# A change to a kernel

A Trainium2 kernel in raw Bass. Each change is traced through the code before it is run; then its result is given, and at the end why.

## The inputs

The reference program's inputs, by name, type and shape:

~~~text
x: float32 [4096, 128]
adj: float32 [4096, 4096]
L0_gnn_x2: float32 [4096, 128]
L0_gnn_eps1: float32 [1]
L0_gnn_eps2: float32 [1]
L0_gnn_W1: float32 [3, 128, 128]
L0_gnn_b1: float32 [3, 128]
L0_gnn_W2: float32 [3, 128, 128]
L0_gnn_b2: float32 [3, 128]
L0_gnn_Wm: float32 [128, 256]
L0_gnn_bm: float32 [128]
L0_ffn_sW1: float32 [128, 128]
L0_ffn_sb1: float32 [128]
L0_ffn_sW2: float32 [128, 128]
L0_ffn_sb2: float32 [128]
L0_ffn_sW3: float32 [128, 128]
L0_ffn_sb3: float32 [128]
L0_ffn_eW1: float32 [4, 128, 128]
L0_ffn_eb1: float32 [4, 128]
L0_ffn_eW2: float32 [4, 128, 64]
L0_ffn_eb2: float32 [4, 64]
L0_ffn_eW3: float32 [4, 64, 128]
L0_ffn_eb3: float32 [4, 128]
L0_ffn_gW: float32 [128, 4]
L0_ffn_gb: float32 [4]
~~~

## The kernel

This version passes the check below. Parts that the changes do not touch are left out, as marked.

~~~python
from contextlib import ExitStack
import concourse.bass as bass
from concourse import mybir
F32 = mybir.dt.float32
F32R = mybir.dt.float32r
ALU = mybir.AluOpType
ACT = mybir.ActivationFunctionType
AX_X = mybir.AxisListType.X
P = 128
T = 4
ROWS = T * P
NEXP = 4
EH = 64
TOPK = 2
LAYERS = 3
CW = 2
RAW_RING = 8
SPLIT_RING = 4
PIECE_RING = 6
LN_EPS = 1e-5
WROWS = 3 * NEXP
W_MERGE = 2 * LAYERS
W_SHARED = W_MERGE + 2
W_EXP1 = W_SHARED + 3
W_EXP3 = W_EXP1 + NEXP
W_GATE = W_EXP3 + NEXP // 2
W_COLS = W_GATE * P + NEXP
B_SH = 2 * LAYERS
B_EXP1 = B_SH + 2
B_EXP2 = B_EXP1 + NEXP
B_MERGE = B_EXP2 + NEXP // 2
B_OUT = B_MERGE + 1
B_COLS = B_OUT + 1
C_ID = 0
C_SEL = P
# ... lines 36 to 38 left out
STAGES = (
    ("conv", 0, 0), ("conv", 1, 2), ("conv", 2, 4), ("merge", 0, 6), ("tokens", 0, 7),
    ("normalise", 0, 7), ("features", 0, 9), ("logits", 0, 10), ("gate", 0, 10),
    ("mlp", 0, 10), ("exp", 0, 10), ("mlp", 1, 10),
    ("softmax", 0, 10), ("exp", 1, 10), ("top2", 0, 10), ("mlp", 2, 11), ("mlp", 3, 11),
# ... lines 44 to 70 stand in the diff
    CCOLS = CW * ROWS
    XG = NODES // T
    WPIECES = -(-W_COLS // ROWS)
    pieces = sorted([(2 * g, k, g) for g in range(XG) for k in ("a x2", "b x")]
# ... lines 75 to 81 left out
    with ExitStack() as ctx:
        def sb(name, shape, dt=F32):
            return ctx.enter_context(nc.sbuf_tensor(name, shape, dt))
        def sem(name):
            return ctx.enter_context(nc.semaphore(name))
        z_hi = sb("z_hi", [P, NODES, 2 * P], F32R)
        z_lo = sb("z_lo", [P, NODES, 2 * P], F32R)
        adj_raw = sb("adj_raw", [P, RAW_RING, CCOLS])
# ... lines 90 to 94 left out
        w_exp2 = sb("w_exp2", [P, NEXP * EH])
        act_hi = sb("act_hi", [P, 4, ROWS], F32R)
        act_lo = sb("act_lo", [P, 4, ROWS], F32R)
        work = sb("work", [P, 9, ROWS])
        whole = [work[:, 4 + k, :] for k in range(3)]
        ztmp = work[:, 7:9, :]
        x1, ln_x1 = work[:, 7, :], work[:, 8, :]
# ... lines 102 to 107 stand in the diff
        bbc = sb("bbc", [P, NEXP + 2])
        brow = sb("brow", [WROWS, P])
        brow_hi = sb("brow_hi", [WROWS, P], F32R)
        brow_lo = sb("brow_lo", [WROWS, P])
        brow_ext = sb("brow_ext", [WROWS, P], F32R)
        scale = sb("scale", [P, 2])
# ... lines 114 to 119 left out
        waiter = sb("waiter", [P, 2])
        warm = sb("warm", [P, 2])
        freed = sb("freed", [P, 1])
        gl = sb("gl", [P, T, NEXP])
        gm = sb("gm", [P, 4, T])
# ... lines 125 to 129 left out
        rank = sb("rank", [P, T, NEXP])
        gw = sb("gw", [P, T, NEXP])
        gw_hi = sb("gw_hi", [P, T, NEXP], F32R)
        w_ext = sb("w_ext", [P, T, WROWS])
# ... lines 134 to 149 stand in the diff
        y_free, stored, last_stored = sem("y_free"), sem("stored"), sem("last_stored")
        adj_hi_ready, adj_lo_ready, adj_used = sem("adj_hi_ready"), sem("adj_lo_ready"), sem("adj_used")
        z_hi_ready, z_lo_ready = sem("z_hi_ready"), sem("z_lo_ready")
        x2_hi, x2_lo, w_hi_ready, w_lo_ready = sem("x2_hi"), sem("x2_lo"), sem("w_hi_ready"), sem("w_lo_ready")
        ln_part, ln_stats, rstd_step, rstd_ready, ln_done = (
# ... lines 155 to 157 left out
        agg_half_done, agg_hi, agg_lo = sem("agg_half_done"), sem("agg_hi"), sem("agg_lo")
        conv_mm, conv_hi, conv_lo = sem("conv_mm"), sem("conv_hi"), sem("conv_lo")
        conv_whole = [sem("conv_whole_act"), sem("conv_whole_dve")]
        merge_mm, x1_ready, tokens_mm = sem("merge_mm"), sem("x1_ready"), sem("tokens_mm")
        lnT_mm, lnT_hi, lnT_lo = sem("lnT_mm"), sem("lnT_hi"), sem("lnT_lo")
        logits_mm, logits_step, gate_step, gate_exp, gate_ready = (
            sem("logits_mm"), sem("logits_step"), sem("gate_step"), sem("gate_exp"), sem("gate_ready"))
        wT_mm, wT_ready, spread_mm = sem("wT_mm"), sem("wT_ready"), sem("spread_mm")
        mlp_mm, mlp_h = sem("mlp_mm"), sem("mlp_h")
# ... lines 167 to 172 stand in the diff
            return w[:, k * P:(k + 1) * P]
        def tile_cols(t):
            return slice(t * P, (t + 1) * P)
        def weight_cols(k):
            return k * ROWS, min(W_COLS, (k + 1) * ROWS)
        def piece_source(i):
            _, kind, k = pieces[i]
# ... lines 180 to 183 left out
            return slice(T * g, T * g + T)
        def by_tile(ap):
            return ap.rearrange("p (t f) -> p t f", f=P)
        def spread(ap, part):
# ... lines 188 to 193 stand in the diff
            def load_chunk(b, c):
                if not (peeled(b) and c < RAW_RING):
                    sp.wait_ge(adj_hi_ready, b * CHUNKS + (c + 1 - RAW_RING))
                    sp.wait_ge(adj_lo_ready, b * CHUNKS + (c + 1 - RAW_RING))
# ... lines 198 to 200 left out
            def load_xres(n):
                sp.wait_ge(agg_lo, n * 2 + 1)
                sp.dma_start(xres[:], xT[:, bass.ds(n * ROWS, ROWS)]).then_inc(xres_landed, 16)
# ... lines 204 to 212 left out
            sp.dma_start(w_exp2[:], w_exp2_in).then_inc(const_landed, 16)
            for c in range(4, CHUNKS):
                load_chunk(0, c)
            with sp.Fori(1, NB) as b:
                for c in range(CHUNKS):
# ... lines 218 to 227 stand in the diff
        @block.gpsimd
        def _(pool):
            nc.gpsimd.memset(eps[:], LN_EPS).then_inc(y_free, 1)
            nc.gpsimd.memset(mhalf[:], -0.5).then_inc(eps_ready, 1)
            pool.wait_ge(y_free, 1)
            pool.wait_ge(eps_ready, 1)
            def inverse_std(k, slot, ts):
                pool.wait_ge(ln_stats, k)
                nc.gpsimd.tensor_tensor(var[:, slot, ts], mv[:, slot, ts, 1], eps[:, ts], ALU.add
                                        ).then_inc(rstd_step, 1)
                pool.wait_ge(rstd_step, k)
                nc.gpsimd.tensor_tensor(rstd[:, slot, ts], var[:, slot, ts], mhalf[:, ts], ALU.pow
                                        ).then_inc(rstd_ready, 1)
# ... lines 241 to 248 left out
                                                ).then_inc(w_lo_ready, 1)
            with pool.Fori(0, NB - 1) as n:
                inverse_std(n + (XG + 1), 0, slice(0, T))
                pool.wait_ge(out_ready, n + 1)
# ... lines 253 to 261 stand in the diff
                _, old, k = pieces[i - PIECE_RING]
                act.wait_ge({"x": ln_done, "x2": x2_lo, "w": w_lo_ready}[old], k + 1)
                if old != "x":
                    act.wait_ge({"x2": x2_hi, "w": w_hi_ready}[old], k + 1)
                src = piece_source(i)
                act.dma_start(work[:, i % PIECE_RING, 0:src.shape[1]], src).then_inc(piece_landed[i % PIECE_RING], 16)
            def split_piece(i):
                _, kind, k = pieces[i]
# ... lines 270 to 287 left out
            def aggregated(n):
                for v in range(2):
                    if v == 0:
                        act.wait_ge(agg_half_done, n + 1)
                    else:
                        act.wait_ge(adj_used, n * CHUNKS + CHUNKS)
                    nc.scalar.activation(act_hi[:, v, :], agg[v], ACT.Copy, scale=scale[:, v:v + 1]
                                         ).then_inc(agg_hi, 1)
# ... lines 296 to 302 stand in the diff
                        nc.scalar.activation(whole[0][:, part.cols], ps(part, CONV_BANK[s][0]), ACT.Relu,
                                             bias=bias).then_inc(conv_whole[0], 1)
            def features(part):
                act.wait_ge(lnT_mm, part.count(1, 0))
                nc.scalar.activation(act_hi[:, 3, part.cols], ps(part, FEATURES_BANK), ACT.Copy).then_inc(lnT_hi, 1)
            def mlp(part, j):
                b = (B_SH, B_EXP1, B_EXP1 + 1, B_EXP1 + 2, B_EXP1 + 3, B_SH + 1, B_EXP2, B_EXP2 + 1)[j]
                dst = (whole[0], work[:, 0, :], work[:, 1, :], work[:, 2, :], work[:, 3, :], whole[0],
                       whole[1], whole[2])[j]
                act.wait_ge(mlp_mm, part.count(8, j))
                if j in (0, 5):
                    nc.scalar.activation(act_hi[:, 0, part.cols], ps(part, MLP_BANK[j]), ACT.Relu,
                                         bias=bcol[:, b:b + 1]).then_inc(shared_hi, 1)
# ... lines 316 to 325 stand in the diff
                    conv(part, k)
                if name == "features":
                    features(part)
                if name == "mlp":
                    mlp(part, k)
                if name == "exp":
                    exponential(part, k)
                if name == "rows":
                    rows(part)
# ... lines 335 to 356 left out
            with act.Fori(1, NB) as b:
                for c in range(CHUNKS + LEAD):
                    if c < CHUNKS:
                        split_chunk(b, c)
                    if c == LEAD - 1:
                        aggregated(b - 1)
# ... lines 363 to 372 stand in the diff
                i = nth["x2"][g]
                dve.wait_ge(x2_hi, g + 1)
                nc.vector.tensor_tensor(z_lo[:, node_group(g), P:2 * P], by_tile(work[:, i % PIECE_RING, :]),
# ... lines 376 to 382 left out
            def moments(k, slot, src, tiles):
                for t in tiles:
                    last = nc.vector.bn_stats(stats[:, slot, t, :], src[:, tile_cols(t)])
                last.then_inc(ln_part, 1)
                dve.wait_ge(ln_part, k)
                nc.vector.tensor_copy(waiter[:, 0:1], stats[:, slot, tiles[-1], 0:1])
                for t in tiles:
                    last = nc.vector.bn_aggr(mv[:, slot, t, :], stats[:, slot, t, :])
                last.then_inc(ln_stats, 1)
            def normalise(k, slot, src, dst, tiles):
                dve.wait_ge(rstd_ready, k)
                for t in tiles:
                    last = nc.vector.tensor_scalar(dst[:, tile_cols(t)], src[:, tile_cols(t)],
                                                   mv[:, slot, t, 0:1], rstd[:, slot, t:t + 1],
                                                   ALU.subtract, ALU.mult)
                last.then_inc(ln_done, 1)
# ... lines 399 to 407 left out
            def aggregated(n):
                for v in range(2):
                    dve.wait_ge(agg_hi, n * 2 + (v + 1))
                    nc.vector.scalar_tensor_tensor(out=act_lo[:, v, :], in0=agg[v], scalar=scale[:, v:v + 1],
                                                   in1=act_hi[:, v, :].bitcast(F32), op0=ALU.mult,
                                                   op1=ALU.subtract).then_inc(agg_lo, 1)
            def conv(part, s):
                for v in range(2):
# ... lines 416 to 422 stand in the diff
                        dve.wait_ge(conv_whole[1], part.count(3, s))
                    nc.vector.tensor_tensor(act_lo[:, v, part.cols], whole[v][:, part.cols],
                                            act_hi[:, v, part.cols].bitcast(F32), ALU.subtract
                                            ).then_inc(conv_lo, 1)
            def merge(part):
                dve.wait_ge(merge_mm, part.count(1, 0))
                dve.wait_ge(xres_landed, part.n * 16 + 16)
                nc.vector.scalar_tensor_tensor(out=x1[:, part.cols], in0=ps(part, MERGE_BANK),
# ... lines 431 to 443 stand in the diff
                                        act_hi[:, 3, part.cols].bitcast(F32), ALU.subtract).then_inc(lnT_lo, 1)
            def mlp(part, j):
                if 1 <= j <= NEXP:
                    return
                dve.wait_ge(mlp_h, part.count(8, j))
                if j in (0, 5):
                    src, slot, signal = whole[0][:, part.cols], 0, shared_lo
# ... lines 451 to 457 stand in the diff
                    dve.wait_ge(pair_hi, part.count(2, q))
                nc.vector.tensor_tensor(act_lo[:, slot, part.cols], src, act_hi[:, slot, part.cols].bitcast(F32),
                                        ALU.subtract).then_inc(signal, 1)
            def logits(part):
                ts = part.ts
                dve.wait_ge(logits_mm, part.count(1, 0))
# ... lines 464 to 483 stand in the diff
                dve.wait_ge(gate_step, step(2))
                nc.vector.tensor_tensor(gates[:, ts], ge[:, ts], spread(gm[:, 2], part), ALU.mult
                                        ).then_inc(gate_step, 1)
                dve.wait_ge(gate_step, step(3))
                nc.vector.tensor_reduce(gm[:, 3, ts], gates[:, ts], AX_X, ALU.max).then_inc(gate_step, 1)
# ... lines 489 to 497 stand in the diff
                nc.vector.tensor_tensor(ties[:, ts], other, mine, ALU.is_equal).then_inc(gate_step, 1)
                nc.vector.tensor_tensor(beats[:, ts], other, mine, ALU.is_gt).then_inc(gate_step, 1)
                dve.wait_ge(gate_step, step(2))
                nc.vector.tensor_tensor(ties[:, ts], ties[:, ts],
                                        lower.unsqueeze(1).to_broadcast([P, w, NEXP, NEXP]),
                                        ALU.mult).then_inc(gate_step, 1)
                dve.wait_ge(gate_step, step(3))
                nc.vector.tensor_tensor(beats[:, ts], beats[:, ts], ties[:, ts], ALU.add).then_inc(gate_step, 1)
# ... lines 506 to 512 stand in the diff
                nc.vector.tensor_reduce(gm[:, 1, ts], gw[:, ts], AX_X, ALU.add).then_inc(gate_step, 1)
# ... lines 514 to 521 stand in the diff
                for k in range(2):
                    nc.vector.tensor_copy(w_ext[:, ts, k * NEXP:(k + 1) * NEXP], gw_hi[:, ts].bitcast(F32))
                nc.vector.tensor_tensor(w_ext[:, ts, 2 * NEXP:3 * NEXP], gw[:, ts], gw_hi[:, ts].bitcast(F32),
                                        ALU.subtract).then_inc(gate_ready, 1)
# ... lines 526 to 531 left out
            def stage(part, name, k):
                if name == "conv":
                    conv(part, k)
                if name == "merge":
                    merge(part)
                if name == "tokens":
                    tokens(part)
                if name == "normalise":
                    normalise_x1(part)
                if name == "features":
                    features(part)
                if name == "logits":
                    logits(part)
                if name == "gate":
                    gate(part)
                if name == "softmax":
                    softmax(part)
                if name == "top2":
                    top2(part)
                if name == "mlp":
                    mlp(part, k)
                if name == "out":
                    result(part)
# ... lines 555 to 582 left out
            with dve.Fori(1, NB) as b:
                for c in range(CHUNKS + LEAD):
                    if c < CHUNKS:
                        split_chunk(b, c)
                    if c == LEAD - 1:
                        aggregated(b - 1)
# ... lines 589 to 598 stand in the diff
                nc.tensor.matmul(dst, wtile(w_hi, k), xh, start=start, stop=False)
                nc.tensor.matmul(dst, wtile(w_lo, k), xh, start=False, stop=False)
            def lo_pass(dst, k, xl, stop):
                return nc.tensor.matmul(dst, wtile(w_hi, k), xl, start=False, stop=stop)
            def aggregate(b, c, v):
# ... lines 604 to 606 left out
                for k in range(CW):
# ... lines 608 to 613 left out
                    ins = nc.tensor.matmul(agg[v], zh, al, start=False, stop=(c == CHUNKS - 1 and k == CW - 1))
                return ins
            def conv(part, s):
                for v in range(2):
                    k, dst = LAYERS * v + s, ps(part, CONV_BANK[s][v])
# ... lines 619 to 646 stand in the diff
            def logits(part):
                pe.wait_ge(lnT_hi, part.count(1, 0))
                pe.wait_ge(lnT_lo, part.count(1, 0))
                for i, t in enumerate(part.tiles):
                    dst = gate_ps(part)[:, i].rearrange("p k e -> p (k e)")
                    nc.tensor.matmul(dst, act_hi[:, 3, tile_cols(t)], w_gate[:], start=True, stop=False,
                                     skip_group_check=True)
                    ins = nc.tensor.matmul(dst[:, 0:NEXP], act_lo[:, 3, tile_cols(t)], w_gate[:, 0:NEXP],
                                           start=False, stop=True, skip_group_check=True)
                ins.then_inc(logits_mm, 1)
# ... lines 657 to 663 stand in the diff
                    k = W_SHARED if j == 0 else W_EXP1 + j - 1
                    hi_passes(dst, k, act_hi[:, 3, part.cols], True)
                    lo_pass(dst, k, act_lo[:, 3, part.cols], True).then_inc(mlp_mm, 1)
                elif j == 5:
                    pe.wait_ge(mlp_h, part.count(8, 1))
# ... lines 669 to 671 left out
                else:
                    q = j - 6
                    pe.wait_ge(mlp_h, part.count(8, 2 * q + 2))
                    for i in range(2):
                        e = 2 * q + i
                        ins = nc.tensor.matmul(dst[i * EH:(i + 1) * EH], w_exp2[:, e * EH:(e + 1) * EH],
# ... lines 678 to 694 stand in the diff
                dst = ps(part, OUT_BANK)
                pe.wait_ge(shared_lo, part.count(2, 1))
                pe.wait_ge(mlp_h, part.count(8, 6))
# ... lines 698 to 706 left out
            def stage(part, name, k):
                if name == "conv":
                    conv(part, k)
                if name == "merge":
                    merge(part)
                if name == "tokens":
                    tokens(part)
                if name == "features":
                    features(part)
                if name == "logits":
                    logits(part)
                if name == "mlp":
                    mlp(part, k)
                if name == "rows":
                    rows(part)
                if name == "spread":
                    spread_weights(part)
                if name == "out":
                    output(part)
# ... lines 726 to 739 left out
            with pe.Fori(1, NB) as b:
                for c, v, step in PASSES:
                    ins = aggregate(b, c, v)
                    if v == 1:
                        ins.then_inc(adj_used, 1)
                    elif c == CHUNKS - 1:
                        ins.then_inc(agg_half_done, 1)
# ... lines 747 to 755 stand in the diff
    nb = n // ROWS
    adj = a["adj"].reshape(nb, P, T, nb, P, T).transpose(0, 4, 3, 5, 2, 1).reshape(nb * P, n * T)
    eW3 = a["L0_ffn_eW3"]
    weights = np.concatenate(
# ... lines 760 to 778 left out
    xT = a["x"].reshape(nb, P, T, P).transpose(3, 0, 2, 1).reshape(P, n)
# ... lines 780 to 793 left out
    rows, width = inputs["x"].shape
# ... lines 795 to 799 left out
~~~

## The check

Each version is built for the chip and then run in the instruction-level simulator with its race detector on. The run must end, and the outputs must be finite and agree with the reference within bounds. A version can fail by a data race, a semaphore race, a deadlock, NaN or inf, wrong values, a read of memory that it has not written, or a refusal by the build. The simulator fills memory that was never written with NaN and refuses most reads of bytes that still belong to an earlier tile.

## Change 1, to the kernel above

~~~diff
--- before.py
+++ after.py
@@ -44,27 +44,31 @@
     ("mlp", 4, 11), ("rows", 0, 12), ("mlp", 5, 12), ("mlp", 6, 12), ("mlp", 7, 12),
     ("spread", 0, 12), ("out", 0, 14),
 )
-JOINED = ("gate", "exp", "softmax", "top2", "rows", "spread")
+BOTH = None
+LAST = (
+    (0, "input", 0), (1, "input", 0), (0, "conv", 0), (1, "conv", 0), (0, "conv", 1),
+    (1, "conv", 1), (0, "conv", 2), (1, "conv", 2), (0, "merge", 0), (1, "merge", 0),
+    (0, "tokens", 0), (1, "tokens", 0), (0, "normalise", 0), (1, "normalise", 0),
+    (0, "features", 0), (1, "features", 0), (0, "logits", 0), (1, "logits", 0), (BOTH, "gate", 0),
+    (0, "mlp", 0), (1, "mlp", 0), (BOTH, "exp", 0), (0, "mlp", 1), (1, "mlp", 1),
+    (BOTH, "softmax", 0), (BOTH, "exp", 1), (BOTH, "top2", 0), (0, "mlp", 2), (1, "mlp", 2),
+    (0, "mlp", 3), (1, "mlp", 3), (0, "mlp", 4), (1, "mlp", 4), (0, "mlp", 5), (BOTH, "rows", 0),
+    (1, "mlp", 5), (0, "mlp", 6), (1, "mlp", 6), (BOTH, "spread", 0), (0, "pair", 0),
+    (1, "pair", 0), (0, "mlp", 7), (1, "mlp", 7), (0, "pair", 1), (1, "pair", 1), (0, "out", 0),
+    (1, "out", 0),
+)
 LEAD = 2
 GATE_STEPS = 17
 class Part:
-    def __init__(self, n, half=None, joined=False):
-        self.n, self.half, self.joined = n, half, joined
+    def __init__(self, n, half=None):
+        self.n, self.half = n, half
         self.tiles = range(T) if half is None else range(half * T // 2, (half + 1) * T // 2)
         self.cols = slice(self.tiles[0] * P, (self.tiles[-1] + 1) * P)
         self.ts = slice(self.tiles[0], self.tiles[-1] + 1)
         self.width = len(self.tiles)
-        self.banks = (6, 7, 0, 1) if half == 1 else (2, 3, 4, 5)
-    def count(self, per, before, k=0, size=1):
-        if self.half is None:
-            return self.n * per + (before + k + 1)
-        return self.n * per + (2 * before + self.half * size + k + 1)
-    def whole(self, per, before, k=0, size=1):
+        self.norm = n + (2 if half == 1 else 1)
+    def count(self, per, before, k=0):
         return self.n * per + (before + k + 1)
-    def both(self, per, before):
-        return self.n * per + (2 * (before + 1) if self.joined else before + 1)
-def parts_of(n, name):
-    return [Part(n, joined=True)] if name in JOINED else [Part(n, 0), Part(n, 1)]
 def gnn_moe_kernel(nc, adj, x, xT, x2, weights, w_exp2_in, bias_cols, bias_bc, bias_rows, consts, out):
     NB, NODES = adj.shape[0] // P, adj.shape[1] // ROWS
     CHUNKS = NODES // CW
@@ -102,6 +106,7 @@
         xres = sb("xres", [P, ROWS])
         y = sb("y", [P, ROWS])
         wT = sb("wT", [WROWS, ROWS], F32R)
+        wT_plain = sb("wT_plain", [NEXP, ROWS])
         cst = sb("cst", [P, C_COLS])
         sel = sb("sel", [WROWS, 2 * P], F32R)
         bcol = sb("bcol", [P, B_COLS])
@@ -134,16 +139,16 @@
         banks = ctx.enter_context(nc.psum_tensor("banks", [P, 8, ROWS], F32))
         agg = [banks[:, v, :] for v in range(2)]
         def ps(part, which):
-            return banks[:, part.banks["ABCD".index(which)], part.cols]
+            return banks[:, 2 + "ABCD".index(which), part.cols]
         CONV_BANK = (("A", "B"), ("C", "D"), ("A", "B"))
         MERGE_BANK, TOKENS_BANK, FEATURES_BANK, GATE_BANK = "C", "D", "A", "B"
         MLP_BANK = "CDABCDAC"
         ROWS_BANK, SPREAD_BANK, OUT_BANK = "B", ("B", "D"), "A"
         def spread_ps(part, q):
-            return banks[:, Part(part.n).banks["ABCD".index(SPREAD_BANK[q])], part.cols]
+            return ps(part, SPREAD_BANK[q])
         def gate_ps(part):
-            b = banks[:, part.banks["ABCD".index(GATE_BANK)], 0:T * 2 * NEXP]
-            return b.rearrange("p (t k e) -> p t k e", t=T, k=2)[:, part.ts]
+            b = ps(part, GATE_BANK)[:, 0:T * 2 * NEXP]
+            return b.rearrange("p (t k e) -> p t k e", t=T, k=2)
         adj_landed = [sem(f"adj_landed{k}") for k in range(RAW_RING)]
         piece_landed = [sem(f"piece_landed{k}") for k in range(PIECE_RING)]
         const_landed, xres_landed = sem("const_landed"), sem("xres_landed")
@@ -167,6 +172,20 @@
         shared_hi, shared_lo = sem("shared_hi"), sem("shared_lo")
         pair_gated, pair_hi, pair_lo = sem("pair_gated"), sem("pair_hi"), sem("pair_lo")
         out_mm, out_ready = sem("out_mm"), sem("out_ready")
+        def of_halves(name):
+            return [sem(f"{name}_half{h}") for h in range(2)]
+        last_weights = sem("last_weights")
+        last_conv_in = [of_halves(f"last_conv{v}_in") for v in range(2)]
+        last_conv_mm = [of_halves(f"last_conv{v}_mm") for v in range(2)]
+        last_merge_mm, last_x1, last_tokens_mm = (
+            of_halves("last_merge_mm"), of_halves("last_x1"), of_halves("last_tokens_mm"))
+        last_lnT_mm, last_lnT, last_logits_mm, last_logits = (
+            of_halves("last_lnT_mm"), of_halves("last_lnT"), of_halves("last_logits_mm"), of_halves("last_logits"))
+        last_mlp_mm, last_mlp_h, last_gated = (
+            of_halves("last_mlp_mm"), of_halves("last_mlp_h"), of_halves("last_gated"))
+        last_gate_weights, last_rows_mm, last_rows, last_spread_mm = (
+            sem("last_gate_weights"), sem("last_rows_mm"), sem("last_rows"), sem("last_spread_mm"))
+        last_out_mm, last_out = of_halves("last_out_mm"), of_halves("last_out")
         x_rows = x.rearrange("(b p t) f -> b p (t f)", p=P, t=T)
         x2_rows = x2.rearrange("(b p t) f -> b p (t f)", p=P, t=T)
         def wtile(w, k):
@@ -188,6 +207,22 @@
             return ap[:, part.ts].unsqueeze(2).to_broadcast([P, part.width, NEXP])
         def peeled(b):
             return isinstance(b, int)
+        W_SLOTS = -(-W_COLS // CCOLS)
+        w_plain = adj_raw[:, 0:W_SLOTS, :].rearrange("p k c -> p (k c)")
+        halves = [Part(NB - 1, h) for h in range(2)]
+        last_block = Part(NB - 1)
+        def last_ps(which, part):
+            return banks[:, ((0, 2, 3, 6), (1, 4, 5, 7))[part.half]["WXYZ".index(which)], part.cols]
+        LAST_CONV, LAST_MERGE, LAST_TOKENS, LAST_FEATURES, LAST_GATE = "XY", "Z", "X", "Y", "W"
+        LAST_MLP = "ZXYWZXYW"
+        last_rows_bank, last_spread_bank, last_out_bank = 6, (7, 2), (6, 4)
+        def last_gate_ps(part):
+            return last_ps(LAST_GATE, part)[:, 0:part.width * NEXP].rearrange("p (t e) -> p t e", e=NEXP)
+        def last_stages(functions):
+            for half, name, k in LAST:
+                if name in functions:
+                    part = last_block if half is BOTH else halves[half]
+                    functions[name](part, k)
         block = ctx.enter_context(nc.Block())
         @block.sync
         def _(sp):
@@ -218,10 +253,14 @@
                     load_chunk(b, c)
                     if c == RAW_RING + 1:
                         load_xres(b - 1)
-            load_xres(NB - 1)
-            for half in range(2):
-                part = Part(NB - 1, half)
-                sp.wait_ge(out_ready, part.count(1, 0))
+            last = (NB - 1) * CHUNKS + CHUNKS - RAW_RING + W_SLOTS
+            sp.wait_ge(adj_hi_ready, last)
+            sp.wait_ge(adj_lo_ready, last)
+            sp.dma_start(w_plain[:, 0:W_COLS], weights).then_inc(last_weights, 16)
+            sp.wait_ge(adj_lo_ready, NB * CHUNKS)
+            sp.dma_start(xres[:], xT[:, (NB - 1) * ROWS:NB * ROWS]).then_inc(xres_landed, 16)
+            for part in halves:
+                sp.wait_ge(last_out[part.half], 1)
                 sp.dma_start(out[:, (NB - 1) * ROWS + part.cols.start:(NB - 1) * ROWS + part.cols.stop],
                              y[:, part.cols]).then_inc(last_stored, 16)
             sp.wait_ge(last_stored, 32)
@@ -253,9 +292,8 @@
                 pool.dma_start(out[:, bass.ds(n * ROWS, ROWS)], y[:]).then_inc(stored, 16)
                 pool.wait_ge(stored, n * 16 + 16)
                 nc.gpsimd.tensor_tensor(freed[:], eps[:, 0:1], eps[:, 0:1], ALU.add).then_inc(y_free, 1)
-            for half in range(2):
-                part = Part(NB - 1, half)
-                inverse_std(part.count(1, 0) + XG, 0, part.ts)
+            for part in halves:
+                inverse_std(part.norm + XG, 0, part.ts)
         @block.scalar
         def _(act):
             def load_piece(i):
@@ -296,7 +334,7 @@
             def conv(part, s):
                 for v in range(2):
                     bias = bcol[:, LAYERS * v + s:LAYERS * v + s + 1]
-                    act.wait_ge(conv_mm, part.count(6, 2 * s, v, 2))
+                    act.wait_ge(conv_mm, part.count(6, 2 * s, v))
                     nc.scalar.activation(act_hi[:, v, part.cols], ps(part, CONV_BANK[s][v]), ACT.Relu,
                                          bias=bias).then_inc(conv_hi, 1)
                     if v == 0:
@@ -316,10 +354,10 @@
                 nc.scalar.activation(dst[:, part.cols], ps(part, MLP_BANK[j]), ACT.Relu,
                                      bias=bcol[:, b:b + 1]).then_inc(mlp_h, 1)
             def exponential(part, which):
-                act.wait_ge(gate_step, part.whole(GATE_STEPS, 1 if which == 0 else 6))
+                act.wait_ge(gate_step, part.count(GATE_STEPS, 1 if which == 0 else 6))
                 nc.scalar.activation(ge[:, part.ts], gd[:, part.ts], ACT.Exp).then_inc(gate_exp, 1)
             def rows(part):
-                act.wait_ge(wT_mm, part.whole(1, 0))
+                act.wait_ge(wT_mm, part.count(1, 0))
                 nc.scalar.activation(wT[:, part.cols], ps(part, ROWS_BANK)[0:WROWS], ACT.Copy).then_inc(wT_ready, 1)
             def stage(part, name, k):
                 if name == "conv":
@@ -363,10 +401,32 @@
                     for name, k, at in STAGES:
                         if at == c - LEAD:
                             stage(Part(b - 1), name, k)
-            aggregated(NB - 1)
-            for name, k, _ in STAGES:
-                for part in parts_of(NB - 1, name):
-                    stage(part, name, k)
+            def last_relu(dst, src, bias_col):
+                return nc.scalar.activation(dst, src, ACT.Relu, bias=bcol[:, bias_col:bias_col + 1])
+            def last_conv_input(part, _):
+                act.wait_ge(agg_half_done, NB)
+                nc.scalar.activation(work[:, 4, part.cols], agg[0][:, part.cols], ACT.Copy, scale=scale[:, 0:1]
+                                     ).then_inc(last_conv_in[0][part.half], 1)
+            def last_conv(part, s):
+                act.wait_ge(last_conv_mm[0][part.half], s + 1)
+                last_relu(work[:, 4, part.cols], last_ps(LAST_CONV[0], part), s
+                          ).then_inc(last_conv_in[0][part.half], 1)
+            def last_features(part, _):
+                act.wait_ge(last_lnT_mm[part.half], 1)
+                nc.scalar.activation(work[:, 6, part.cols], last_ps(LAST_FEATURES, part), ACT.Copy
+                                     ).then_inc(last_lnT[part.half], 1)
+            def last_mlp(part, j):
+                b = (B_SH, B_EXP1, B_EXP1 + 1, B_EXP1 + 2, B_EXP1 + 3, B_SH + 1, B_EXP2, B_EXP2 + 1)[j]
+                slot = (4, 0, 1, 2, 3, 4, 5, 6)[j]
+                act.wait_ge(last_mlp_mm[part.half], j + 1)
+                last_relu(work[:, slot, part.cols], last_ps(LAST_MLP[j], part), b
+                          ).then_inc(last_mlp_h[part.half], 1)
+            def last_gate_rows(part, _):
+                act.wait_ge(last_rows_mm, 1)
+                nc.scalar.activation(wT_plain[:], banks[0:NEXP, last_rows_bank, :], ACT.Copy
+                                     ).then_inc(last_rows, 1)
+            last_stages({"input": last_conv_input, "conv": last_conv, "features": last_features,
+                         "exp": exponential, "mlp": last_mlp, "rows": last_gate_rows})
         @block.vector
         def _(dve):
             def split_x2(g):
@@ -416,7 +476,7 @@
                     if v == 0:
                         dve.wait_ge(conv_whole[0], part.count(3, s))
                     else:
-                        dve.wait_ge(conv_hi, part.count(6, 2 * s, 1, 2))
+                        dve.wait_ge(conv_hi, part.count(6, 2 * s, 1))
                         nc.vector.tensor_scalar(whole[1][:, part.cols], ps(part, CONV_BANK[s][1]),
                                                 bcol[:, LAYERS + s:LAYERS + s + 1], 0.0, ALU.add, ALU.max
                                                 ).then_inc(conv_whole[1], 1)
@@ -431,13 +491,13 @@
                                                scalar=bcol[:, B_MERGE:B_MERGE + 1], in1=xres[:, part.cols],
                                                op0=ALU.add, op1=ALU.add).then_inc(x1_ready, 1)
             def tokens(part):
-                bank = banks[:, part.banks["ABCD".index(TOKENS_BANK)], :]
+                bank = ps(part, TOKENS_BANK)
                 dve.wait_ge(tokens_mm, part.count(1, 0))
-                nc.vector.tensor_copy(waiter[:, 1:2], bank[:, part.cols.start:part.cols.start + 1])
-                moments(part.count(1, 0) + XG, 0, bank, part.tiles)
+                nc.vector.tensor_copy(waiter[:, 1:2], bank[:, 0:1])
+                moments(part.norm + XG, 0, bank, part.tiles)
             def normalise_x1(part):
-                bank = banks[:, part.banks["ABCD".index(TOKENS_BANK)], :]
-                normalise(part.count(1, 0) + XG, 0, bank, ln_x1, part.tiles)
+                bank = ps(part, TOKENS_BANK)
+                normalise(part.norm + XG, 0, bank, ln_x1, part.tiles)
             def features(part):
                 dve.wait_ge(lnT_hi, part.count(1, 0))
                 nc.vector.tensor_tensor(act_lo[:, 3, part.cols], ps(part, FEATURES_BANK),
@@ -451,7 +511,7 @@
                 else:
                     q = j - 6
                     src, slot, signal = whole[1 + q][:, part.cols], 1 + q, pair_lo
-                    dve.wait_ge(spread_mm, part.whole(2, q))
+                    dve.wait_ge(spread_mm, part.count(2, q))
                     nc.vector.tensor_tensor(src, src, spread_ps(part, q), ALU.mult).then_inc(pair_gated, 1)
                     dve.wait_ge(pair_gated, part.count(2, q))
                     nc.vector.tensor_copy(act_hi[:, slot, part.cols], src).then_inc(pair_hi, 1)
@@ -464,20 +524,22 @@
                 nc.vector.tensor_tensor(gl[:, ts], gate_ps(part)[:, :, 0],
                                         bbc[:, 0:NEXP].unsqueeze(1).to_broadcast([P, part.width, NEXP]),
                                         ALU.add).then_inc(logits_step, 1)
-                dve.wait_ge(logits_step, part.count(2, 0, 0, 2))
+                dve.wait_ge(logits_step, part.count(2, 0))
                 nc.vector.tensor_tensor(gl[:, ts], gate_ps(part)[:, :, 1], gl[:, ts], ALU.add
                                         ).then_inc(logits_step, 1)
             def gate(part):
+                dve.wait_ge(logits_step, part.count(2, 1))
+                softmax_argument(part)
+            def softmax_argument(part):
                 ts = part.ts
-                dve.wait_ge(logits_step, part.both(2, 1))
                 nc.vector.tensor_reduce(gm[:, 0, ts], gl[:, ts], AX_X, ALU.max).then_inc(gate_step, 1)
-                dve.wait_ge(gate_step, part.whole(GATE_STEPS, 0))
+                dve.wait_ge(gate_step, part.count(GATE_STEPS, 0))
                 nc.vector.tensor_tensor(gd[:, ts], gl[:, ts], spread(gm[:, 0], part), ALU.subtract
                                         ).then_inc(gate_step, 1)
             def softmax(part):
                 ts = part.ts
-                step = lambda k: part.whole(GATE_STEPS, 1 + k)
-                dve.wait_ge(gate_exp, part.whole(2, 0))
+                step = lambda k: part.count(GATE_STEPS, 1 + k)
+                dve.wait_ge(gate_exp, part.count(2, 0))
                 nc.vector.tensor_reduce(gm[:, 1, ts], ge[:, ts], AX_X, ALU.add).then_inc(gate_step, 1)
                 dve.wait_ge(gate_step, step(1))
                 nc.vector.reciprocal(gm[:, 2, ts], gm[:, 1, ts]).then_inc(gate_step, 1)
@@ -489,9 +551,9 @@
                 dve.wait_ge(gate_step, step(4))
                 nc.vector.tensor_tensor(gd[:, ts], gates[:, ts], spread(gm[:, 3], part), ALU.subtract
                                         ).then_inc(gate_step, 1)
-            def top2(part):
+            def chosen(part):
                 ts, w = part.ts, part.width
-                step = lambda k: part.whole(GATE_STEPS, 6 + k)
+                step = lambda k: part.count(GATE_STEPS, 6 + k)
                 mine = gates[:, ts].unsqueeze(3).to_broadcast([P, w, NEXP, NEXP])
                 other = gates[:, ts].unsqueeze(2).to_broadcast([P, w, NEXP, NEXP])
                 lower = cst[:, C_LOWER:C_LOWER + NEXP * NEXP].rearrange("p (e j) -> p e j", e=NEXP)
@@ -506,7 +568,7 @@
                 dve.wait_ge(gate_step, step(4))
                 nc.vector.tensor_reduce(rank[:, ts], beats[:, ts], AX_X, ALU.add).then_inc(gate_step, 1)
                 dve.wait_ge(gate_step, step(5))
-                dve.wait_ge(gate_exp, part.whole(2, 1))
+                dve.wait_ge(gate_exp, part.count(2, 1))
                 nc.vector.scalar_tensor_tensor(out=gw[:, ts], in0=rank[:, ts], scalar=float(TOPK) - 0.5,
                                                in1=ge[:, ts], op0=ALU.is_lt, op1=ALU.mult).then_inc(gate_step, 1)
                 dve.wait_ge(gate_step, step(6))
@@ -514,8 +576,11 @@
                 dve.wait_ge(gate_step, step(7))
                 nc.vector.reciprocal(gm[:, 2, ts], gm[:, 1, ts]).then_inc(gate_step, 1)
                 dve.wait_ge(gate_step, step(8))
-                nc.vector.tensor_tensor(gw[:, ts], gw[:, ts], spread(gm[:, 2], part), ALU.mult
-                                        ).then_inc(gate_step, 1)
+                return nc.vector.tensor_tensor(gw[:, ts], gw[:, ts], spread(gm[:, 2], part), ALU.mult)
+            def top2(part):
+                ts = part.ts
+                step = lambda k: part.count(GATE_STEPS, 6 + k)
+                chosen(part).then_inc(gate_step, 1)
                 dve.wait_ge(gate_step, step(9))
                 nc.vector.tensor_copy(gw_hi[:, ts], gw[:, ts]).then_inc(gate_step, 1)
                 dve.wait_ge(gate_step, step(10))
@@ -589,10 +654,57 @@
                     for name, k, at in STAGES:
                         if at == c - LEAD:
                             stage(Part(b - 1), name, k)
-            aggregated(NB - 1)
-            for name, k, _ in STAGES:
-                for part in parts_of(NB - 1, name):
-                    stage(part, name, k)
+            def last_conv_input(part, _):
+                dve.wait_ge(adj_used, NB * CHUNKS)
+                nc.vector.tensor_scalar(work[:, 5, part.cols], agg[1][:, part.cols], scale[:, 1:2], None, ALU.mult
+                                        ).then_inc(last_conv_in[1][part.half], 1)
+            def last_conv(part, s):
+                dve.wait_ge(last_conv_mm[1][part.half], s + 1)
+                nc.vector.tensor_scalar(work[:, 5, part.cols], last_ps(LAST_CONV[1], part),
+                                        bcol[:, LAYERS + s:LAYERS + s + 1], 0.0, ALU.add, ALU.max
+                                        ).then_inc(last_conv_in[1][part.half], 1)
+            def last_merge(part, _):
+                dve.wait_ge(last_merge_mm[part.half], 1)
+                dve.wait_ge(xres_landed, NB * 16)
+                nc.vector.scalar_tensor_tensor(out=x1[:, part.cols], in0=last_ps(LAST_MERGE, part),
+                                               scalar=bcol[:, B_MERGE:B_MERGE + 1], in1=xres[:, part.cols],
+                                               op0=ALU.add, op1=ALU.add).then_inc(last_x1[part.half], 1)
+            def last_bank(which, part):
+                return banks[:, ((0, 2, 3, 6), (1, 4, 5, 7))[part.half]["WXYZ".index(which)], :]
+            def last_tokens(part, _):
+                dve.wait_ge(last_tokens_mm[part.half], 1)
+                bank = last_bank(LAST_TOKENS, part)
+                nc.vector.tensor_copy(waiter[:, 1:2], bank[:, part.cols.start:part.cols.start + 1])
+                moments(part.norm + XG, 0, bank, part.tiles)
+            def last_normalise(part, _):
+                normalise(part.norm + XG, 0, last_bank(LAST_TOKENS, part), ln_x1, part.tiles)
+            def last_logit(part, _):
+                dve.wait_ge(last_logits_mm[part.half], 1)
+                nc.vector.tensor_tensor(gl[:, part.ts], last_gate_ps(part),
+                                        bbc[:, 0:NEXP].unsqueeze(1).to_broadcast([P, part.width, NEXP]),
+                                        ALU.add).then_inc(last_logits[part.half], 1)
+            def last_gate(part, _):
+                for h in range(2):
+                    dve.wait_ge(last_logits[h], 1)
+                softmax_argument(part)
+            def last_top2(part, _):
+                chosen(part).then_inc(last_gate_weights, 1)
+            def last_pair(part, q):
+                dve.wait_ge(last_mlp_h[part.half], 7 + q)
+                dve.wait_ge(last_spread_mm, q + 1)
+                src = work[:, 5 + q, part.cols]
+                nc.vector.tensor_tensor(src, src, banks[:, last_spread_bank[q], part.cols], ALU.mult
+                                        ).then_inc(last_gated[part.half], 1)
+            def last_result(part, _):
+                dve.wait_ge(last_out_mm[part.half], 1)
+                dve.wait_ge(y_free, NB)
+                nc.vector.scalar_tensor_tensor(out=y[:, part.cols], in0=banks[:, last_out_bank[part.half], part.cols],
+                                               scalar=bcol[:, B_OUT:B_OUT + 1], in1=x1[:, part.cols],
+                                               op0=ALU.add, op1=ALU.add).then_inc(last_out[part.half], 1)
+            last_stages({"input": last_conv_input, "conv": last_conv, "merge": last_merge, "tokens": last_tokens,
+                         "normalise": last_normalise, "logits": last_logit, "gate": last_gate,
+                         "softmax": lambda part, _: softmax(part), "top2": last_top2, "pair": last_pair,
+                         "out": last_result})
         @block.tensor
         def _(pe):
             def hi_passes(dst, k, xh, start):
@@ -619,28 +731,28 @@
                     if s == 0:
                         pe.wait_ge(agg_lo, part.n * 2 + (v + 1))
                     else:
-                        pe.wait_ge(conv_hi, part.count(6, 2 * s - 2, v, 2))
+                        pe.wait_ge(conv_hi, part.count(6, 2 * s - 2, v))
                     hi_passes(dst, k, act_hi[:, v, part.cols], True)
                     if s > 0:
-                        pe.wait_ge(conv_lo, part.count(6, 2 * s - 2, v, 2))
+                        pe.wait_ge(conv_lo, part.count(6, 2 * s - 2, v))
                     lo_pass(dst, k, act_lo[:, v, part.cols], True).then_inc(conv_mm, 1)
             def merge(part):
                 dst = ps(part, MERGE_BANK)
                 for v in range(2):
-                    pe.wait_ge(conv_hi, part.count(6, 4, v, 2))
+                    pe.wait_ge(conv_hi, part.count(6, 4, v))
                     hi_passes(dst, W_MERGE + v, act_hi[:, v, part.cols], v == 0)
-                    pe.wait_ge(conv_lo, part.count(6, 4, v, 2))
+                    pe.wait_ge(conv_lo, part.count(6, 4, v))
                     ins = lo_pass(dst, W_MERGE + v, act_lo[:, v, part.cols], v == 1)
                 ins.then_inc(merge_mm, 1)
             def tokens(part):
                 pe.wait_ge(x1_ready, part.count(1, 0))
-                bank = banks[:, part.banks["ABCD".index(TOKENS_BANK)], :]
+                bank = ps(part, TOKENS_BANK)
                 for t in part.tiles:
                     ins = nc.tensor.transpose(bank[:, tile_cols(t)], x1[:, tile_cols(t)], cst[:, C_ID:C_ID + P])
                 ins.then_inc(tokens_mm, 1)
             def features(part):
-                pe.wait_ge(ln_done, part.count(1, 0) + XG)
-                bank = banks[:, part.banks["ABCD".index(FEATURES_BANK)], :]
+                pe.wait_ge(ln_done, part.norm + XG)
+                bank = ps(part, FEATURES_BANK)
                 for t in part.tiles:
                     ins = nc.tensor.transpose(bank[:, tile_cols(t)], ln_x1[:, tile_cols(t)], cst[:, C_ID:C_ID + P])
                 ins.then_inc(lnT_mm, 1)
@@ -657,7 +769,7 @@
             def mlp(part, j):
                 dst = ps(part, MLP_BANK[j])
                 if j == 3:
-                    pe.wait_ge(logits_step, part.count(2, 0, 1, 2))
+                    pe.wait_ge(logits_step, part.count(2, 1))
                 if j == 4:
                     pe.wait_ge(mlp_h, part.count(8, 0))
                 if j <= NEXP:
@@ -678,17 +790,17 @@
                                                work[:, e, part.cols], start=True, stop=True)
                     ins.then_inc(mlp_mm, 1)
             def rows(part):
-                pe.wait_ge(mlp_h, part.both(8, 3))
-                pe.wait_ge(gate_ready, part.whole(1, 0))
-                bank = banks[:, part.banks["ABCD".index(ROWS_BANK)], :]
+                pe.wait_ge(mlp_h, part.count(8, 3))
+                pe.wait_ge(gate_ready, part.count(1, 0))
+                bank = ps(part, ROWS_BANK)
                 for t in part.tiles:
                     ins = nc.tensor.transpose(bank[0:WROWS, tile_cols(t)], w_ext[:, t, :], cst[:, C_ID:C_ID + P])
                 ins.then_inc(wT_mm, 1)
             def spread_weights(part):
-                pe.wait_ge(wT_ready, part.whole(1, 0))
+                pe.wait_ge(wT_ready, part.count(1, 0))
                 for q in range(2):
                     if q == 1:
-                        pe.wait_ge(mlp_h, part.both(8, 5))
+                        pe.wait_ge(mlp_h, part.count(8, 5))
                     nc.tensor.matmul(spread_ps(part, q), sel[:, tile_cols(q)], wT[:, part.cols],
                                      start=True, stop=True).then_inc(spread_mm, 1)
             def output(part):
@@ -747,9 +859,80 @@
                     for name, k, at in STAGES:
                         if at == step:
                             stage(Part(b - 1), name, k)
-            for name, k, _ in STAGES:
-                for part in parts_of(NB - 1, name):
-                    stage(part, name, k)
+            def plain(dst, k, rhs, start=True, stop=True):
+                return nc.tensor.matmul(dst, wtile(w_plain, k), rhs, start=start, stop=stop)
+            def last_conv(part, s):
+                for v in range(2):
+                    pe.wait_ge(last_conv_in[v][part.half], s + 1)
+                    plain(last_ps(LAST_CONV[v], part), LAYERS * v + s, work[:, 4 + v, part.cols]
+                          ).then_inc(last_conv_mm[v][part.half], 1)
+            def last_merge(part, _):
+                for v in range(2):
+                    pe.wait_ge(last_conv_in[v][part.half], LAYERS + 1)
+                    ins = plain(last_ps(LAST_MERGE, part), W_MERGE + v, work[:, 4 + v, part.cols], v == 0, v == 1)
+                ins.then_inc(last_merge_mm[part.half], 1)
+            def last_transposes(which, src, part):
+                for t in part.tiles:
+                    dst = last_ps(which, part)[:, tile_cols(t - part.tiles[0])]
+                    ins = nc.tensor.transpose(dst, src[:, tile_cols(t)], cst[:, C_ID:C_ID + P])
+                return ins
+            def last_tokens(part, _):
+                pe.wait_ge(last_x1[part.half], 1)
+                last_transposes(LAST_TOKENS, x1, part).then_inc(last_tokens_mm[part.half], 1)
+            def last_features(part, _):
+                pe.wait_ge(ln_done, part.norm + XG)
+                last_transposes(LAST_FEATURES, ln_x1, part).then_inc(last_lnT_mm[part.half], 1)
+            def last_logit(part, _):
+                pe.wait_ge(last_lnT[part.half], 1)
+                for i, t in enumerate(part.tiles):
+                    ins = nc.tensor.matmul(last_gate_ps(part)[:, i], work[:, 6, tile_cols(t)],
+                                           w_plain[:, W_GATE * P:W_COLS], start=True, stop=True,
+                                           skip_group_check=True)
+                ins.then_inc(last_logits_mm[part.half], 1)
+            def last_mlp(part, j):
+                dst = last_ps(LAST_MLP[j], part)
+                if j == 3:
+                    pe.wait_ge(last_logits[part.half], 1)
+                needed = {4: 1, 5: 2, 6: 3, 7: 5}
+                if j in needed:
+                    pe.wait_ge(last_mlp_h[part.half], needed[j])
+                if j <= NEXP:
+                    ins = plain(dst, W_SHARED if j == 0 else W_EXP1 + j - 1, work[:, 6, part.cols])
+                elif j == 5:
+                    ins = plain(dst, W_SHARED + 1, work[:, 4, part.cols])
+                else:
+                    for i in range(2):
+                        e = 2 * (j - 6) + i
+                        ins = nc.tensor.matmul(dst[i * EH:(i + 1) * EH], w_exp2[:, e * EH:(e + 1) * EH],
+                                               work[:, e, part.cols], start=True, stop=True)
+                ins.then_inc(last_mlp_mm[part.half], 1)
+            def last_gate_rows(part, _):
+                pe.wait_ge(last_gate_weights, 1)
+                pe.wait_ge(last_mlp_h[0], 5)
+                for t in part.tiles:
+                    ins = nc.tensor.transpose(banks[0:NEXP, last_rows_bank, tile_cols(t)], gw[:, t, :],
+                                              cst[:, C_ID:C_ID + P])
+                ins.then_inc(last_rows_mm, 1)
+            def last_spread(part, _):
+                pe.wait_ge(last_rows, 1)
+                for q, (h, done) in enumerate(((1, 5), (0, 6))):
+                    pe.wait_ge(last_mlp_h[h], done)
+                    nc.tensor.matmul(banks[:, last_spread_bank[q], :],
+                                     cst[0:NEXP, C_SEL + q * P:C_SEL + (q + 1) * P], wT_plain[:],
+                                     start=True, stop=True).then_inc(last_spread_mm, 1)
+            def last_output(part, _):
+                pe.wait_ge(last_mlp_h[part.half], 6)
+                dst = banks[:, last_out_bank[part.half], part.cols]
+                nc.tensor.matmul(dst, brow[0:NEXP], wT_plain[:, part.cols], start=True, stop=False)
+                plain(dst, W_SHARED + 2, work[:, 4, part.cols], False, False)
+                for q in range(2):
+                    pe.wait_ge(last_gated[part.half], q + 1)
+                    ins = plain(dst, W_EXP3 + q, work[:, 5 + q, part.cols], False, q == 1)
+                ins.then_inc(last_out_mm[part.half], 1)
+            pe.wait_ge(last_weights, 16)
+            last_stages({"conv": last_conv, "merge": last_merge, "tokens": last_tokens,
+                         "features": last_features, "logits": last_logit, "mlp": last_mlp,
+                         "rows": last_gate_rows, "spread": last_spread, "out": last_output})
 def _layout(a):
     import numpy as np
     n = a["adj"].shape[0]
~~~

### Trace

1. Hunks in order.
 - Tables: `JOINED` goes, `LAST` gives the final block's order, and `Part` drops `banks`, `whole` and `both` and gains `norm`.
 - Buffers: `wT_plain` is added. `ps` becomes banks 2 to 5. Some 20 `last_*` semaphores, `w_plain` (a view of `adj_raw`) and `last_ps` (half 0: banks 0, 2, 3, 6; half 1: 1, 4, 5, 7) are added.
 - SP: weights are loaded into `w_plain`, `xres` has a new wait, and stores wait on `last_out`.
 - Pool: `inverse_std` uses `part.norm`.
 - ACT, DVE, PE: count renames; `top2` splits into `chosen`; the final `aggregated` and stage loops become plain-fp32 `last_*` code.

2. Counts. In the loop `half` is None, so `count` equals the old first branch and `norm` is n+1. For the last block `norm` is NB and NB+1. The Pool loop ends at n = NB-2 with k = NB-1+XG, so k continues at NB+XG and NB+1+XG. DVE issues moments and normalise in the same half order. This closes.

3. Weights. W_MERGE=6, W_SHARED=8, W_EXP1=11, W_EXP3=15, W_GATE=17, so W_COLS = 2180. CCOLS = 1024 and W_SLOTS = 3. Slots 0 to 2 must be free of the last block's chunks. With CHUNKS a multiple of 8, the last chunks in them are CHUNKS-8 to CHUNKS-6, split at count (NB-1)·CHUNKS + CHUNKS - 8 + 3, which is `last` for both the hi and lo semaphores. PE waits `last_weights` 16. Closed.

4. `xres`. Its previous reader is `merge(NB-2)` on DVE at c = 8. The DMA waits `adj_lo_ready` NB·CHUNKS, signalled by the last split, later in the DVE queue. `xres_landed` gets NB-1 loads in the loop and one here, matching `NB * 16`. `y_free` gets one from the memset and NB-1 from the loop, matching `y_free, NB`. Two stores make `last_stored` 32. Closed.

5. Size of the problem. `_layout` makes adj [nb·128, n·4], so NODES = 4·NB and CHUNKS = 2·NB. The stage at 14 runs at c = 16, which needs CHUNKS + 2 > 16, so CHUNKS ≥ 15. With NODES = 64 `z_hi` and `z_lo` alone take 128 KiB, and with the rings, `work` and `act_*` the total passes 208 KiB. The 8-slot ring then leaves CHUNKS = 16 (NB = 8) as the natural size. `wT_plain` adds only 2 KiB.

6. Final-block banks after the first convolution. Merge writes Z (6, 7). Tokens go to X after `last_x1`, features to Y after `ln_done`. Gate uses W (0, 1), read earlier as agg; PE has already taken both halves' `last_conv_in` signals. MLP is "ZXYWZXYW": j=3 waits `last_logits`; j=4, 5, 6, 7 wait `last_mlp_h` 1, 2, 3, 5, covering the banks' earlier readers and work 0 to 3. Rows use bank 6 after half 0 reaches 5. Spread uses bank 7 after half 1 reaches 5 and bank 2 after half 0 reaches 6. Output uses bank 6 after `last_rows` and bank 4 after half 1 reaches 6. All close.

7. Deadlock? ACT runs (0, mlp 5), then rows, then (1, mlp 5). PE's rows wait for `last_mlp_h[0]` 5 (mlp 4, earlier on ACT) and `last_gate_weights` from DVE, whose `exp` inputs are also earlier on ACT. DVE's pairs wait for mlp 6 and 7 and spread, in `LAST` order. No cycle is found.

8. `work` reuse. Slot 4 is written by ACT after `agg_half_done` NB; its last reader, DVE's shared lo subtraction of block NB-2, is at stage 12, c = 14, before the split of chunk 15. Slot 6 holds features until ACT's mlp 7 rewrites it after eight `last_mlp_mm`. Slot 5 is written by DVE only after the matmul that reads it, and by ACT mlp 6 later. Closed.

9. New operands. `gw` is transposed as fp32 [128, 4] into four partitions of bank 6; `cst[0:NEXP]` and `wT_plain` share partitions 0 to 3. No operand exceeds a bank, and GpSimd gets no PSUM operand. The contents of `brow[0:NEXP]` and the selector rows are set on left-out lines.

10. Entry to the final block: is bank 2 free when PE starts `last_conv(half 0, s=0)`? For v=0 the write goes to X = bank 2 after `pe.wait_ge(last_conv_in[0][part.half], s + 1)`, which is an ACT signal only. The DVE signal `last_conv_in[1]` is awaited only for v=1, bank 3.

11. Who last used bank 2? `OUT_BANK` is "A", which is `2 + 0`. Block NB-2's output is stage ("out", 0, 14); DVE runs `result(Part(NB-2))` at c = 16 of the last iteration. The body of `result` is left out, but the output bank must be evacuated there. The removed code had DVE's `aggregated(NB - 1)` after the loop, and PE's first conv waited `agg_lo, part.n * 2 + (v + 1)`, so DVE's read was ordered before PE's write for v=0 too. That wait has gone.

12. Is there another chain? ACT's `last_conv_input` waits `agg_half_done, NB`, a PE signal. PE's last aggregation depends on the lo split of chunk 15, which DVE issues at c = 15. With CHUNKS = 16, c = 16 has no split, so `result` lies after DVE's last signal toward PE. The next DVE increment toward PE is `last_conv_in[1][0]`, not yet awaited. `out_ready` goes to Pool, whose `y_free` returns to DVE only. The weights DMA waits for chunk 10's split. ACT's late stages (rows and mlp at 12) do not wait for `result`. No edge remains.

13. Consequence with CHUNKS = 16: PE may write bank 2, columns 0 to 255, while DVE reads the whole of it. The Trainium skill's PSUM page says that the hardware does not arbitrate a TensorE write and a VectorE read in one bank and quadrant, and asks for a semaphore guard by bank. Half 1's X is bank 4, whose older users precede DVE's c = 15 signal. With CHUNKS = 24 the later splits would order `result`, so the finding depends on the size.

14. Weighing. Counts, slots and later banks close. The one open place is PE's first write of bank 2 against `result(NB-2)`. It is an unordered pair on any schedule when CHUNKS = 16, the size that the stage table fits. A detector based on ordering should report it before any output is compared. The forecast is a data race on PSUM bank 2.

Verdict before the run: it fails with a data race (chance of passing: 30 in 100).

### Result

The version failed with a data race.

~~~text
PsumBankConflict: PSUM bank conflict (core 0): PE WRITE(banks) and the earlier DVE READ(banks) both use PSUM bank 2, partitions 0-31, and nothing orders them: the earlier instruction is DVE instruction #660 and engine PE is only synchronized with DVE instructions through #659.
Prior Instruction I-1180 : DVE TensorScalarPtr wait:S[y_free]>=R[DVE_DVE___fori_934_i_snap_937] out=[dt.float32@y_set:[[512, 128], [1, 512]]] in=[dt.float32@banks_set+1024:[[4096, 128], [1, 512]], dt.float32@bcol_set+15:[[16, 128], [1, 1]], dt.float32@work_set+3584:[[4608, 128], [1, 512]]] op0=AluOpType.add reverse0=False op1=AluOpType.add reverse1=False apply_transpose=False is_tensor_scalar_addr=False is_scalar_tensor_tensor=True is_tensor_tensor_scan=False negate_second_output=False  update:S[out_ready]++1
Current Instruction I-1950 :  PE Matmult wait:S[last_conv0_in_half0]>=1 out=[dt.float32@banks_set+1024:[[4096, 128], [1, 256]]] in=[dt.float32@work_set+2048:[[4608, 128], [1, 256]], dt.float32@adj_raw_set:[[8192, 128], [1, 128]]] start_tensor_calc=True stop_tensor_calc=True tile_size=(128, 128) tile_position=(0, 0)  update:S[last_conv0_mm_half0]++1
~~~

## Trying a fix

Steps 10 to 12 found this fault: I-1180, DVE #660 with `out_ready` ++1, is `result(Part(NB - 2))`; I-1950 is PE's first write of bank 2, waiting only for `last_conv0_in_half0`. PE needs that `out_ready` count, NB - 1, before its final stages.

~~~diff
--- before.py
+++ after.py
@@ -931,4 +931,5 @@
                 ins.then_inc(last_out_mm[part.half], 1)
             pe.wait_ge(last_weights, 16)
+            pe.wait_ge(out_ready, NB - 1)
             last_stages({"conv": last_conv, "merge": last_merge, "tokens": last_tokens,
                          "features": last_features, "logits": last_logit, "mlp": last_mlp,
~~~

The loop runs `result` for blocks 0 to NB - 2, so `out_ready` ends at NB - 1, and that increment sits on the reading instruction. The final block uses `last_out`, so the count is exact. `result` needs only PE work already issued and Pool's `y_free`, so no cycle appears. Later bank handovers look ordered; the remaining risk is a second fault on left-out lines, such as the contents of `brow` or the selector rows. Chance of passing: 85 in 100.

The patched version passed the check.

The run bears out the fault and the wait. The patch cures it: the `out_ready` increment is on the reading instruction, and the wait stands before PE's first final matmul. The patched version was not run on a chip. `last_conv0_in_half0` is the only wait that I-1950 carries; PE has also awaited `last_weights` before it, and that does not order `result` either. Taking `last_conv_in[1][0]` before v=0 would also order the pair. The count rests partly on left-out `result` lines.

## Why change 1 failed

A PE write into a PSUM bank and quadrant must be ordered after DVE's last read there. In the passing kernel, PE's `agg_lo` wait did this, since DVE's `aggregated(NB - 1)` stood after the loop.

The Trainium skill's PSUM page says TensorE writes and VectorE reads of one bank and quadrant are not arbitrated, so an overlap there raises an error and can give wrong data; whether the two would overlap on a chip was not tried.

The trace in hindsight. The forecast before the first run was right. Steps 10 to 12 decided it: they name the bank, the ACT-only wait and the lost `agg_lo` wait, which the diff shows. Step 8's "written by DVE only after the matmul that reads it" is false: the first DVE write of slot 5 waits `adj_used`, and `last_pair` rewrites it before the output matmul reads it. Step 1's "Some 20 `last_*` semaphores" is false as a count of semaphores: the diff adds 19 names, and they make 37 semaphores. Step 11's `result` body rested on left-out lines; the message confirms the bank 2 read, and its #659 fits 16 chunks. The patched version's pass agrees that the later bank handovers close, as step 14 weighed them.

To carry over. When a peeled last block replaces a loop's tail with new waits, check that the first write of each PSUM bank is ordered, by its own wait or by an earlier one in its queue, after the last access to that bank by every other engine.
